# A change to a kernel

A Trainium2 kernel in Tile. Each change is traced through the code before it is run; then its result is given, and at the end why.

## The inputs

From the reference program:

~~~python
kernel_name = 'mk_seq_preln_d1_jaxref_r4_3aadac'
_drawn_inputs = setup_inputs
def setup_inputs(seed: int=0):
    np.random.seed(seed)
    _w = jnp.asarray
    def _L0_attn_setup():
        import jax, jax.numpy as jnp
        import numpy as np
        B, S, D = (4, 256, 512)
        H, G = (16, 2)
        HD = D // H
        def rotate_half(x):
            x1, x2 = (x[..., :x.shape[-1] // 2], x[..., x.shape[-1] // 2:])
            return jnp.concatenate([-x2, x1], axis=-1)
        key = jax.random.key(seed)
        ks = jax.random.split(key, 9)
        scale = 0.02
        return {'x': jax.random.normal(ks[0], (B, S, D), jnp.float32), 'wq': jax.random.normal(ks[1], (D, D), jnp.float32) * scale, 'bq': jnp.zeros((D,), jnp.float32), 'wk': jax.random.normal(ks[2], (D, G * HD), jnp.float32) * scale, 'bk': jnp.zeros((G * HD,), jnp.float32), 'wv': jax.random.normal(ks[3], (D, G * HD), jnp.float32) * scale, 'bv': jnp.zeros((G * HD,), jnp.float32), 'wo': jax.random.normal(ks[4], (D, D), jnp.float32) * scale, 'bo': jnp.zeros((D,), jnp.float32)}
    _L0_attn_in = _L0_attn_setup()
    def _L0_ffn_setup():
        import jax, jax.numpy as jnp
        import numpy as np
        E4M3_MAX = 448.0
        def _quant_e4m3(t):
            amax = jnp.max(jnp.abs(t)).astype(jnp.float32)
            scale = jnp.maximum(amax / E4M3_MAX, 1e-12)
            fp8 = (t.astype(jnp.float32) / scale).astype(jnp.float8_e4m3fn)
            return (fp8, scale)
        def _scaled_mm(a_fp8, b_fp8, sa, sb):
            acc = jnp.matmul(a_fp8.astype(jnp.float32), b_fp8.astype(jnp.float32))
            return (acc * (sa * sb)).astype(jnp.bfloat16)
        key = jax.random.key(seed)
        k1, k2 = jax.random.split(key)
        x = jax.random.normal(k1, (4, 512, 512), dtype=jnp.bfloat16)
        weight = (jax.random.normal(k2, (512, 512), dtype=jnp.bfloat16) * 0.02).astype(jnp.bfloat16)
        return {'x': x, 'weight': weight}
    _L0_ffn_in = _L0_ffn_setup()
    _d = {'L0_attn_x': _L0_attn_in['x'], 'L0_attn_wq': _L0_attn_in['wq'], 'L0_attn_bq': _L0_attn_in['bq'], 'L0_attn_wk': _L0_attn_in['wk'], 'L0_attn_bk': _L0_attn_in['bk'], 'L0_attn_wv': _L0_attn_in['wv'], 'L0_attn_bv': _L0_attn_in['bv'], 'L0_attn_wo': _L0_attn_in['wo'], 'L0_attn_bo': _L0_attn_in['bo'], 'L0_ffn_weight': _L0_ffn_in['weight']}
    _x0 = _d['L0_attn_x']
    _d['L0_attn_x'] = jax.random.normal(jax.random.fold_in(jax.random.key(seed), 1), (2, 2048, 512), dtype=_x0.dtype)
    del _x0
    return _d
def setup_inputs(seed=0):
    import zlib
    import numpy as np
    out = dict(_drawn_inputs(seed))
    spreads = {'L0_attn_bq': (0.0, 0.8),
     'L0_attn_bk': (0.0, 0.8),
     'L0_attn_bv': (0.0, 0.1),
     'L0_attn_bo': (0.0, 0.1)}
    factors = {'L0_attn_wq': 8.0, 'L0_attn_wk': 8.0, 'L0_attn_wv': 8.0}
    for name, (base, spread) in spreads.items():
        noise = np.random.default_rng([zlib.crc32(name.encode()), seed]).standard_normal(out[name].shape)
        drawn = base * np.exp(spread * noise) if base else spread * noise
        out[name] = jnp.asarray(drawn.astype(out[name].dtype))
    for name, factor in factors.items():
        out[name] = (out[name] * factor).astype(out[name].dtype)
    return out
~~~

## The kernel

This version passes the check below. Lines that stand in the diff are not repeated here, as marked.

~~~python
from contextlib import ExitStack
import concourse.bass as bass
import concourse.tile as tile
from concourse import bass_isa, mybir
from concourse._compat import with_exitstack
from concourse.masks import make_identity
F32 = mybir.dt.float32
F32R = mybir.dt.float32r
BF16 = mybir.dt.bfloat16
U32 = mybir.dt.uint32
AF = mybir.ActivationFunctionType
ALU = mybir.AluOpType
AX = mybir.AxisListType
P = 128
HEADS = 16
GROUPS = 2
HD = 32
TB = 512
NT = TB // P
EPS = 1e-5
E4M3_MAX = 448.0
@with_exitstack
def preln_attn_fp8_ffn_kernel(
    ctx: ExitStack,
    tc: tile.TileContext,
    x: bass.AP,
    wq: bass.AP,
    bq: bass.AP,
    wk: bass.AP,
    bk: bass.AP,
    wv: bass.AP,
    bv: bass.AP,
    wo: bass.AP,
    bo: bass.AP,
    w_ffn: bass.AP,
    cos_t: bass.AP,
    sin_t: bass.AP,
    rot_t: bass.AP,
    out: bass.AP,
):
    nc = tc.nc
    B, S, D = x.shape
    NB = S // TB
    NTS = S // P
    NKB = S // TB
    DC = D // P
    NBLK = B * NB
# ... lines 48 to 71 stand in the diff
        t = xpool.tile([P, NT, D], F32, tag="x", name=f"x_{name}_{n}")
        nc.sync.dma_start(t, x_in[n])
        return t
    x0 = load_x(0, "kv")
    wk_sb = const.tile([P, DC, KD], F32, tag="wk", name="wk_sb")
    nc.scalar.dma_start(wk_sb, wk.rearrange("(c p) n -> p c n", p=P))
    wv_sb = const.tile([P, DC, KD], F32, tag="wv", name="wv_sb")
    nc.scalar.dma_start(wv_sb, wv.rearrange("(c p) n -> p c n", p=P))
    rot_sb = const.tile([P, P], F32, tag="rot", name="rot_sb")
    nc.scalar.dma_start(rot_sb, rot_t)
    wq_sb = const.tile([P, DC, D], F32, tag="wq", name="wq_sb")
    nc.scalar.dma_start(wq_sb, wq.rearrange("(c p) n -> p c n", p=P))
    bq_sb = const.tile([P, DC], F32, tag="bq", name="bq_sb")
    bk_sb = const.tile([KD, 1], F32, tag="bk", name="bk_sb")
    with nc.allow_non_contiguous_dma(reason="biases onto partitions"):
        nc.scalar.dma_start(bq_sb, bq.rearrange("(c p) -> p c", p=P))
        nc.scalar.dma_start(bk_sb, bk.rearrange("(p o) -> p o", o=1))
    bv_sb = const.tile([P, KD], F32, tag="bv", name="bv_sb")
    nc.scalar.dma_start(bv_sb, bv.partition_broadcast(P))
    wo_sb = const.tile([P, DC, D], F32, tag="wo", name="wo_sb")
    nc.scalar.dma_start(wo_sb, wo.rearrange("(c p) n -> p c n", p=P))
    bo_sb = const.tile([P, D], F32, tag="bo", name="bo_sb")
    nc.scalar.dma_start(bo_sb, bo.partition_broadcast(P))
    ident = const.tile([P, P], F32, tag="ident", name="ident")
    make_identity(nc, ident)
    ident_bf = const.tile([P, P], BF16, tag="ident_bf", name="ident_bf")
    nc.vector.tensor_copy(ident_bf, ident)
    neg_half = const.tile([P, NT], F32, tag="neg_half", name="neg_half")
    nc.gpsimd.memset(neg_half, -0.5)
    ones = const.tile([P, HD], F32, tag="ones", name="ones")
    nc.gpsimd.memset(ones, 1.0)
    sel = const.tile([P, 4, P], F32R, tag="sel", name="sel")
# ... lines 104 to 121 stand in the diff
        nc.gpsimd.tensor_tensor(rstd, var, neg_half, ALU.pow)
    def quantized_scale(amax, scale, inv):
        whole = small.tile([P, 1], F32, tag="whole", name="whole")
        nc.gpsimd.partition_all_reduce(whole, amax, P, bass_isa.ReduceOp.max)
        nc.vector.tensor_scalar(scale, whole, 1.0 / E4M3_MAX, 1e-12, ALU.mult, ALU.max)
        nc.vector.reciprocal(inv, scale)
    def round_e4m3(dst, v, magic):
        nc.vector.tensor_scalar(
            magic.bitcast(U32), v.bitcast(U32), 0x7F800000, None, ALU.bitwise_and
        )
        nc.vector.tensor_scalar(magic, magic, 2.0**-6, 1.5 * 2.0**20, ALU.max, ALU.mult)
        nc.gpsimd.tensor_tensor(v, v, magic, ALU.add)
        nc.vector.tensor_tensor(dst, v, magic, ALU.subtract)
# ... lines 135 to 141 stand in the diff
    rstd1 = const.tile([P, NBLK, NT], F32, tag="rstd1", name="rstd1")
    def load_tables(n):
        blk = n % NB
        csb = cs.tile([P, 2, TB], F32, tag="cs", name=f"cs_{n}")
        nc.sync.dma_start(csb[:, 0, :], cos_t[:, blk * TB : (blk + 1) * TB])
# ... lines 147 to 153 stand in the diff
                xt[:, i, :],
                mean1[:, n, i : i + 1],
                rstd1[:, n, i : i + 1],
# ... lines 157 to 170 stand in the diff
        yield
        r = bank(f"r_{name}")
        nc.tensor.matmul(r[:rows], rot_sb[:rows, :rows], q[:rows], start=True, stop=True)
        u = t2(f"u_{name}")
        nc.vector.tensor_tensor(u[:rows], r[:rows], csb[:rows, 1, :], ALU.mult)
        nc.gpsimd.tensor_tensor(q[:rows], q[:rows], csb[:rows, 0, :], ALU.mult)
# ... lines 177 to 183 stand in the diff
        kS[0, g] = key_tile("kS", 0, g)
        dkS[0, g] = key_tile("dkS", 0, g)
        for b in range(1, B):
            for what, far in (("kS", kS_far), ("dkS", dkS_far)):
                far[b, g] = dram.tile(
                    [P, S], F32, tag=f"{what}_far_{b}_{g}", name=f"{what}_far_{b}_{g}"
                )
    def fetch_keys(what, b, g):
        near, far = (kS, kS_far) if what == "kS" else (dkS, dkS_far)
        near[b, g] = key_tile(what, b, g)
        nc.sync.dma_start(near[b, g].bitcast(F32), far[b, g])
    def project_kv(n, xt=None):
        b, blk = divmod(n, NB)
        if xt is None:
            xt = load_x(n, "kv")
            yield
            yield
        csb = load_tables(n)
        yield from layernorm_stats(xt, mean1[:, n, :], rstd1[:, n, :], f"1_{n}")
        yield
        xnT = wide.tile([P, DC, TB], F32, tag="xnT", name=f"xnT_kv_{n}")
        yield from normalized(n, xt, xnT, f"kv_{n}")
# ... lines 206 to 224 stand in the diff
                nc.tensor.matmul(
                    pv[:, :KD],
                    xnT[:, c, i * P : (i + 1) * P],
                    wv_sb[:, c, :],
                    start=(c == 0),
                    stop=(c == DC - 1),
                )
            nc.vector.tensor_tensor(
                vX[b][:, blk * NT + i, :, :],
                pv[:, :KD].rearrange("p (g d) -> p g d", g=GROUPS),
# ... lines 235 to 249 stand in the diff
                    part = (lo if r >= 2 else hi)[g * HD : (g + 1) * HD, :].bitcast(F32)
                    rows = slice(r * HD, (r + 1) * HD)
                    if b == 0:
                        nc.sync.dma_start(near[b, g][rows, cols].bitcast(F32), part)
                    else:
# ... lines 255 to 332 stand in the diff
    amax2 = const.tile([P, NBLK * NT], F32, tag="amax2", name="amax2")
    y_far = [
        dram.tile([P, NT, D], F32, tag=f"y_far_{n}", name=f"y_far_{n}") for n in range(NBLK)
# ... lines 336 to 357 stand in the diff
        yield from layernorm_stats(xt, mean2[:, n, :], rstd2[:, n, :], f"2_{n}")
        yield
        for i in range(NT):
            t = t2(f"xn2_{n}_{i}")
            nc.vector.tensor_scalar(
                t,
                xt[:, i, :],
                mean2[:, n, i : i + 1],
                rstd2[:, n, i : i + 1],
                ALU.subtract,
                ALU.mult,
            )
            nc.vector.tensor_reduce(
                amax2[:, n * NT + i : n * NT + i + 1], t, AX.X, ALU.max, apply_absolute_value=True
            )
            yield
# ... lines 374 to 390 stand in the diff
        quantized_scale(wmax1, w_scale, inv)
        yield
        for o in range(DC):
            v = t2(f"w_scaled_{o}")
            nc.vector.tensor_scalar(v, w[o], inv, None, ALU.mult)
            magic = t2(f"w_magic_{o}")
# ... lines 397 to 403 stand in the diff
            yield
# ... lines 405 to 440 stand in the diff
                next(queue[0])
# ... lines 442 to 570 stand in the diff
    x_inv = small.tile([P, 1], F32, tag="x_inv", name="x_inv")
    quantized_scale(xmax, x_scale, x_inv)
    y_scale = small.tile([P, 1], F32, tag="y_scale", name="y_scale")
    nc.vector.tensor_tensor(y_scale, x_scale, w_scale, ALU.mult)
    for n in range(NBLK):
        yt = wide.tile([P, NT, D], F32, tag="attn", name=f"y_{n}", bufs=2)
        nc.sync.dma_start(yt, y_far[n])
        for half in range(NT // 2):
            v = ppool.tile([P, 2, D], F32, tag="p", name=f"v8_{n}_{half}")
            magic = ppool.tile([P, 2, D], F32, tag="p", name=f"magic_{n}_{half}")
            xq = ppool.tile([P, 2, D], BF16, tag="p", name=f"xq_{n}_{half}")
            for h in range(2):
                i = 2 * half + h
                nc.vector.tensor_scalar(
                    v[:, h, :],
                    yt[:, i, :],
                    mean2[:, n, i : i + 1],
                    rstd2[:, n, i : i + 1],
                    ALU.subtract,
                    ALU.mult,
                )
            nc.vector.tensor_scalar(v, v, x_inv, None, ALU.mult)
            round_e4m3(xq, v, magic)
            for h in range(2):
                i = 2 * half + h
                tp = ps_s.tile([P, DC, P], BF16, tag="s", name=f"xtp_{n}_{i}")
                for c in range(DC):
# ... lines 598 to 604 stand in the diff
                    )
                y = w2.tile([P, D], BF16, tag="w2", name=f"y_{n}_{i}")
                nc.scalar.activation(y, py, AF.Copy, scale=y_scale)
                nc.gpsimd.tensor_tensor(yt[:, i, :], yt[:, i, :], y, ALU.add)
        nc.sync.dma_start(y_out[n], yt)
_INS = [
    "L0_attn_x",
    "L0_attn_wq",
    "L0_attn_bq",
    "L0_attn_wk",
    "L0_attn_bk",
    "L0_attn_wv",
    "L0_attn_bv",
    "L0_attn_wo",
    "L0_attn_bo",
    "L0_ffn_weight",
]
_OUTS = [((2, 2048, 512), "float32")]
def _tables(seq):
    import numpy as np
    exponent = np.arange(0, HD, 2, dtype=np.float32) / np.float32(HD)
    inv_freq = np.float32(1.0) / np.power(np.float64(2500), exponent).astype(np.float32)
    freqs = np.outer(inv_freq, np.arange(seq, dtype=np.float32)).astype(np.float32)
    freqs = np.tile(freqs, (P // (HD // 2), 1))
    rot = np.zeros((P, P), np.float32)
    for m in range(P):
        lower = m % HD < HD // 2
        rot[m + HD // 2 if lower else m - HD // 2, m] = -1.0 if lower else 1.0
    return {"cos": np.cos(freqs), "sin": np.sin(freqs), "rot": rot}
def kernel(**inputs):
    import numpy as _np
    import concourse.bacc as _bacc
    import concourse.tile as _tile
    from concourse import mybir as _mybir
    from concourse.bass_utils import run_bass_kernel_spmd as _run
    nc = _bacc.Bacc("TRN2", target_bir_lowering=False, num_devices=1)
    arrays, args = {}, []
    given = {name: inputs[name] for name in _INS}
    given.update(_tables(inputs["L0_attn_x"].shape[1]))
    for name, a in given.items():
        a = _np.ascontiguousarray(a)
        arrays[f"in_{name}_dram"] = a
        args.append(nc.dram_tensor(f"in_{name}_dram", a.shape, _mybir.dt.from_np(a.dtype), kind="ExternalInput").ap())
    for i, (shape, dtype) in enumerate(_OUTS):
        dt = _mybir.dt.from_np(_np.dtype(dtype))
        args.append(nc.dram_tensor(f"out_{i}_dram", shape, dt, kind="ExternalOutput").ap())
    with _tile.TileContext(nc) as tc:
        preln_attn_fp8_ffn_kernel(tc, *args)
    r = _run(nc, [arrays], core_ids=[0])
    return r.results[0]["out_0_dram"]
~~~

## The check

Each version is built for the chip and then run in the instruction-level simulator with its race detector on. The run must end, and the outputs must be finite and agree with the reference within bounds. A version can fail by a data race, a semaphore race, a deadlock, NaN or inf, wrong values, a read of memory that it has not written, or a refusal by the build. The simulator fills memory that was never written with NaN and refuses most reads of bytes that still belong to an earlier tile. Tile gives a tile its slot at its first write; tiles of one tag take their slots in the order in which the code first writes them, while other ready work may be reordered; a deadlock over slots is found when the kernel is built.

## Change 1, to the kernel above

~~~diff
--- before.py
+++ after.py
@@ -48,24 +48,41 @@
     QUADS = HEADS // 4
     KD = GROUPS * HD
     SCALE = 1.0 / HD
+    HB = 256
+    HT = HB // P
+    HALVES = TB // HB
+    ROUND = 4
+    ROUNDS = NTS // ROUND
+    LEAD = 3
     const = ctx.enter_context(tc.tile_pool(name="const", bufs=1))
     xpool = ctx.enter_context(tc.tile_pool(name="x", bufs=2))
     keys = ctx.enter_context(tc.tile_pool(name="keys", bufs=1))
     wide = ctx.enter_context(tc.tile_pool(name="wide", bufs=1))
-    ppool = ctx.enter_context(tc.tile_pool(name="p", bufs=6))
-    papool = ctx.enter_context(tc.tile_pool(name="pa", bufs=2))
+    ppool = ctx.enter_context(tc.tile_pool(name="p", bufs=8))
+    papool = ctx.enter_context(tc.tile_pool(name="pa", bufs=3))
     w2 = ctx.enter_context(tc.tile_pool(name="w2", bufs=6))
     cs = ctx.enter_context(tc.tile_pool(name="cs", bufs=1))
     small = ctx.enter_context(tc.tile_pool(name="small", bufs=4))
     dram = ctx.enter_context(tc.tile_pool(name="dram", bufs=1, space=bass.MemoryType.DRAM))
+    ps_t = ctx.enter_context(tc.tile_pool(name="ps_t", bufs=1, space=bass.MemoryType.PSUM))
     ps_s = ctx.enter_context(tc.tile_pool(name="ps_s", bufs=2, space=bass.MemoryType.PSUM))
-    ps_t = ctx.enter_context(tc.tile_pool(name="ps_t", bufs=2, space=bass.MemoryType.PSUM))
     ps_av = ctx.enter_context(tc.tile_pool(name="ps_av", bufs=1, space=bass.MemoryType.PSUM))
-    ps_sum = ctx.enter_context(tc.tile_pool(name="ps_sum", bufs=1, space=bass.MemoryType.PSUM))
+    ps_work = ctx.enter_context(tc.tile_pool(name="ps_work", bufs=1, space=bass.MemoryType.PSUM))
     def t2(name, dtype=F32):
         return w2.tile([P, TB], dtype, tag="w2", name=name)
-    def bank(name):
-        return ps_s.tile([P, TB], F32, tag="s", name=name)
+    spread = [0]
+    def bank(name, dtype=F32):
+        shape = [P, TB * 4 // mybir.dt.size(dtype)] if dtype != F32 else [P, TB]
+        if attending[0]:
+            return ps_work.tile(shape, dtype, tag="work", name=name)
+        spread[0] += 1
+        kind = spread[0] % 4
+        if kind < 2:
+            return ps_t.tile([P, TB], F32, tag="EO"[kind], name=name)
+        if kind == 2:
+            return ps_work.tile([P, TB], F32, tag="work", name=name)
+        return ps_av.tile([P, TB], F32, tag="av", name=name)
+    attending = [False]
     x_in = x.rearrange("b (n t p) d -> (b n) p t d", t=NT, p=P)
     y_out = out.rearrange("b (n t p) d -> (b n) p t d", t=NT, p=P)
     def load_x(n, name):
@@ -104,18 +121,16 @@
     nc.gpsimd.memset(sel.bitcast(F32), 0.0)
     for j in range(4):
         nc.gpsimd.memset(sel[j * HD : j * HD + 2, j, :].bitcast(F32), -1.0)
-    mrows = []
-    for k in range(2):
-        t = const.tile([P, TB], F32R, tag=f"mrow{k}", name=f"mrow{k}")
-        nc.gpsimd.memset(t.bitcast(F32), 0.0)
-        mrows.append(t)
+    mrow = const.tile([P, HB], F32R, tag="mrow", name="mrow")
+    nc.gpsimd.memset(mrow.bitcast(F32), 0.0)
     def layernorm_stats(src, mean, rstd, name):
         stats = small.tile([P, NT, 6], F32, tag="stats", name=f"stats_{name}")
         mv = small.tile([P, NT, 2], F32, tag="mv", name=f"mv_{name}")
         for i in range(NT):
             nc.vector.bn_stats(stats[:, i, :], src[:, i, :])
             nc.vector.bn_aggr(mv[:, i, :], stats[:, i, :])
-            yield
+            if i % 2:
+                yield
         var = small.tile([P, NT], F32, tag="var", name=f"var_{name}")
         nc.vector.tensor_scalar(var, mv[:, :, 1], EPS, None, ALU.add)
         nc.vector.tensor_copy(mean, mv[:, :, 0])
@@ -135,7 +150,7 @@
     def halves(src, rows, name):
         hi = t2(f"hi_{name}", F32R)
         lo = t2(f"lo_{name}", F32R)
-        nc.gpsimd.tensor_copy(hi[:rows], src)
+        nc.scalar.copy(hi[:rows], src)
         nc.gpsimd.tensor_tensor(lo[:rows], src, hi[:rows].bitcast(F32), ALU.subtract)
         return hi, lo
     mean1 = const.tile([P, NBLK, NT], F32, tag="mean1", name="mean1")
@@ -147,7 +162,7 @@
         nc.sync.dma_start(csb[:, 1, :], sin_t[:, blk * TB : (blk + 1) * TB])
         return csb
     def normalized(n, xt, xnT, name):
-        for i in range(NT):
+        def normalize(i):
             xn = t2(f"xn_{name}_{i}")
             nc.vector.tensor_scalar(
                 xn,
@@ -157,14 +172,24 @@
                 ALU.subtract,
                 ALU.mult,
             )
-            yield
+            return xn
+        xn = normalize(0)
+        yield
+        for i in range(NT):
+            ahead = normalize(i + 1) if i + 1 < NT else None
             tp = bank(f"tp_{name}_{i}")
             for c in range(DC):
                 nc.tensor.transpose(tp[:, c * P : (c + 1) * P], xn[:, c * P : (c + 1) * P], ident)
             nc.scalar.copy(
                 xnT[:, :, i * P : (i + 1) * P], tp.rearrange("p (c t) -> p c t", c=DC)
             )
-        yield
+            xn = ahead
+            yield
+    def product(dst, lhs, rhs):
+        for c in range(DC):
+            nc.tensor.matmul(dst, lhs(c), rhs(c), start=(c == 0), stop=(c == DC - 1))
+            if c < DC - 1:
+                yield
     def rope(dst, src, bias, rows, csb, name):
         q = t2(f"q_{name}")
         nc.scalar.activation(q[:rows], src[:rows], AF.Identity, bias=bias)
@@ -177,7 +202,7 @@
         nc.gpsimd.tensor_tensor(dst, u[:rows], q[:rows], ALU.add)
         yield
     kS, dkS, kS_far, dkS_far, vX = {}, {}, {}, {}, {}
-    k_before = {}
+    kx = const.tile([KD, HB + TB], F32, tag="kx", name="kx")
     def key_tile(what, b, g):
         return keys.tile([P, S], F32R, tag=f"{what}{g}", name=f"{what}_{b}_{g}")
     for g in range(GROUPS):
@@ -206,19 +231,12 @@
         if b not in vX:
             vX[b] = wide.tile([P, NTS, GROUPS, HD], F32, tag="vX", name=f"vX_{b}", bufs=2)
         pk = bank(f"pk_{n}")
-        for c in range(DC):
-            nc.tensor.matmul(
-                pk[:KD], wk_sb[:, c, :], xnT[:, c, :], start=(c == 0), stop=(c == DC - 1)
-            )
-        kx = wide.tile([KD, P + TB], F32, tag="kx", name=f"kx_{n}")
+        yield from product(pk[:KD], lambda c: wk_sb[:, c, :], lambda c: xnT[:, c, :])
         if blk == 0:
-            nc.gpsimd.memset(kx[:, :P], 0.0)
+            nc.gpsimd.memset(kx[:, :HB], 0.0)
         else:
-            nc.gpsimd.tensor_copy(kx[:, :P], k_before.pop(b))
-        yield from rope(kx[:, P:], pk, bk_sb, KD, csb, f"k_{n}")
-        if blk < NB - 1:
-            k_before[b] = small.tile([KD, P], F32, tag="k_before", name=f"k_before_{n}", bufs=1)
-            nc.gpsimd.tensor_copy(k_before[b], kx[:, TB:])
+            nc.gpsimd.tensor_copy(kx[:, :HB], kx[:, TB:])
+        yield from rope(kx[:, HB:], pk, bk_sb, KD, csb, f"k_{n}")
         for i in range(NT):
             pv = bank(f"pv_{n}_{i}")
             for c in range(DC):
@@ -235,15 +253,14 @@
                 bv_sb.rearrange("p (g d) -> p g d", g=GROUPS),
                 ALU.add,
             )
-            if i % 2:
-                yield
+            yield
         cols = slice(blk * TB, (blk + 1) * TB)
         for what, near, far in (("k", kS, kS_far), ("dk", dkS, dkS_far)):
             if what == "k":
-                src = kx[:, P:]
+                src = kx[:, HB:]
             else:
                 src = t2(f"dk_{n}")[:KD]
-                nc.gpsimd.tensor_tensor(src, kx[:, P:], kx[:, :TB], ALU.subtract)
+                nc.gpsimd.tensor_tensor(src, kx[:, HB:], kx[:, :TB], ALU.subtract)
             hi, lo = halves(src, KD, f"{what}_{n}")
             for g in range(GROUPS):
                 for r in range(4):
@@ -255,78 +272,74 @@
                         nc.sync.dma_start(far[b, g][rows, cols], part)
             yield
     q_raw = {}
-    def project_q(n, xt=None):
-        if xt is None:
-            xt = load_x(n, "q")
-            csb = load_tables(n)
-            yield
-            yield
-        else:
-            csb = load_tables(n)
+    def project_q(n):
+        xt = load_x(n, "q")
+        csb = load_tables(n)
+        yield
+        yield
         xnT = wide.tile([P, DC, TB], F32, tag="xnT", name=f"xnT_q_{n}")
         yield from normalized(n, xt, xnT, f"q_{n}")
         q = wide.tile([P, QUADS, TB], F32, tag="q", name=f"q_{n}", bufs=2)
         for m in range(QUADS):
             pq = bank(f"pq_{n}_{m}")
-            for c in range(DC):
-                nc.tensor.matmul(
-                    pq,
-                    wq_sb[:, c, m * P : (m + 1) * P],
-                    xnT[:, c, :],
-                    start=(c == 0),
-                    stop=(c == DC - 1),
-                )
-                if c == 1:
-                    yield
+            yield from product(
+                pq, lambda c, m=m: wq_sb[:, c, m * P : (m + 1) * P], lambda c: xnT[:, c, :]
+            )
             yield from rope(q[:, m, :], pq, bq_sb[:, m : m + 1], P, csb, f"q_{n}_{m}")
         q_raw[n] = q
-    units = [(n, quad) for n in range(NBLK) for quad in range(QUADS)]
+    quads = [(n, quad) for n in range(NBLK) for quad in range(QUADS)]
+    units = [(k, half) for k in range(len(quads)) for half in range(HALVES)]
     qst = {}
-    def stack_queries(u):
-        n, quad = units[u]
+    def stack_queries(k):
+        n, quad = quads[k]
         hi, lo = halves(q_raw[n][:, quad, :], P, f"q_{n}_{quad}")
-        qst[u] = []
+        qst[k] = []
         for j in range(4):
-            t = wide.tile([P, TB], F32R, tag=f"qst{j}", name=f"qst_{u}_{j}", bufs=3)
+            t = wide.tile([P, TB], F32R, tag=f"qst{j}", name=f"qst_{k}_{j}", bufs=2)
             for r in range(4):
                 part = (lo if r % 2 else hi)[j * HD : (j + 1) * HD, :].bitcast(F32)
                 nc.sync.dma_start(t[r * HD : (r + 1) * HD, :].bitcast(F32), part)
-            qst[u].append(t)
-    def group(u):
-        return units[u][1] // (QUADS // GROUPS)
-    parts = {}
-    def scores_for_maxima(u, order):
-        b = units[u][0] // NB
-        part = small.tile([P, NT, 4, NKB], F32, tag="part", name=f"part_{u}", bufs=2)
-        parts[u] = part
-        for i, kb, j in order:
-            s = bank(f"s_{u}_{i}_{kb}_{j}")
-            nc.tensor.matmul(
-                s,
-                qst[u][j][:, i * P : (i + 1) * P],
-                kS[b, group(u)][:, kb * TB : (kb + 1) * TB],
-                start=True,
-                stop=True,
-            )
-            nc.vector.tensor_reduce(part[:, i, j, kb : kb + 1], s, AX.X, ALU.max)
-            yield
+            qst[k].append(t)
+    def batch(k):
+        return quads[k][0] // NB
+    def group(k):
+        return quads[k][1] // (QUADS // GROUPS)
+    def scores_for_maxima():
+        for u, (k, half) in enumerate(units):
+            part = small.tile([P, HT, 4, NKB], F32, tag="part", name=f"part_{u}", bufs=3)
+            for i in range(HT):
+                for kb in range(NKB):
+                    for j in range(4):
+                        s = ps_s.tile([P, TB], F32, tag="s", name=f"s_{u}_{i}_{kb}_{j}")
+                        at = (half * HT + i) * P
+                        nc.tensor.matmul(
+                            s,
+                            qst[k][j][:, at : at + P],
+                            kS[batch(k), group(k)][:, kb * TB : (kb + 1) * TB],
+                            start=True,
+                            stop=True,
+                        )
+                        nc.vector.tensor_reduce(part[:, i, j, kb : kb + 1], s, AX.X, ALU.max)
+                        if j == 1:
+                            yield u
+                    if (i, kb) == (HT - 1, NKB - 1):
+                        mview = mrow.rearrange("p (i j r) -> p i j r", i=HT, j=4)
+                        mx = small.tile([P, HT, 4], F32, tag="mx", name=f"mx_{u}")
+                        nc.vector.tensor_reduce(mx, part, AX.X, ALU.max)
+                        nc.vector.tensor_copy(mview[:, :, :, 0], mx)
+                        nc.vector.tensor_tensor(
+                            mview[:, :, :, 1], mx, mview[:, :, :, 0].bitcast(F32), ALU.subtract
+                        )
+                    yield u
     maxima = {}
     def gather_maxima(u):
-        mrow = mrows[u % 2]
-        mview = mrow.rearrange("p (i j r) -> p i j r", i=NT, j=4)
-        mx = small.tile([P, NT, 4], F32, tag="mx", name=f"mx_{u}")
-        nc.vector.tensor_reduce(mx, parts.pop(u), AX.X, ALU.max)
-        nc.vector.tensor_copy(mview[:, :, :, 0], mx)
-        nc.vector.tensor_tensor(
-            mview[:, :, :, 1], mx, mview[:, :, :, 0].bitcast(F32), ALU.subtract
-        )
         tp = bank(f"mtp_{u}")
-        for i in range(NT):
+        for i in range(HT):
             nc.tensor.transpose(
                 tp[:, i * P : (i + 1) * P], mrow[:, i * P : (i + 1) * P].bitcast(F32), ident
             )
-        mT = wide.tile([P, TB], F32R, tag="mT", name=f"mT_{u}")
-        nc.scalar.copy(mT, tp)
+        mT = wide.tile([P, HB], F32R, tag="mT", name=f"mT_{u}")
+        nc.scalar.copy(mT, tp[:, :HB])
         maxima[u] = mT
     mean2 = const.tile([P, NBLK, NT], F32, tag="mean2", name="mean2")
     rstd2 = const.tile([P, NBLK, NT], F32, tag="rstd2", name="rstd2")
@@ -336,22 +349,14 @@
     ]
     def finish_block(n, attn):
         xt = load_x(n, "res")
-        for _ in range(9):
+        for _ in range(2):
             yield
         for i in range(NT):
             nc.gpsimd.tensor_tensor(xt[:, i, :], xt[:, i, :], bo_sb, ALU.add)
-        for i in range(NT):
             po = bank(f"po_{n}_{i}")
-            for c in range(DC):
-                nc.tensor.matmul(
-                    po,
-                    attn[:, c, i * P : (i + 1) * P],
-                    wo_sb[:, c, :],
-                    start=(c == 0),
-                    stop=(c == DC - 1),
-                )
-                if c == 1:
-                    yield
+            yield from product(
+                po, lambda c, i=i: attn[:, c, i * P : (i + 1) * P], lambda c: wo_sb[:, c, :]
+            )
             nc.vector.tensor_tensor(xt[:, i, :], po, xt[:, i, :], ALU.add)
             yield
         nc.sync.dma_start(y_far[n], xt)
@@ -374,17 +379,17 @@
     w_scale = const.tile([P, 1], F32, tag="w_scale", name="w_scale")
     wT = const.tile([P, DC, D], BF16, tag="wT", name="wT")
     def prepare_weight():
-        w = [w2.tile([P, D], BF16, tag="w2", name=f"w_ffn_{o}") for o in range(DC)]
+        w_all = xpool.tile([P, DC, D], BF16, tag="x", name="w_ffn")
+        w = [w_all[:, o, :] for o in range(DC)]
         wmax = small.tile([P, DC], F32, tag="wmax", name="wmax")
-        w_rows = w_ffn.rearrange("(c p) k -> c p k", p=P)
-        for o in range(DC):
-            nc.sync.dma_start(w[o], w_rows[o])
+        nc.sync.dma_start(w_all, w_ffn.rearrange("(c p) k -> p c k", p=P))
         yield
         yield
         for o in range(DC):
             nc.vector.tensor_reduce(
                 wmax[:, o : o + 1], w[o], AX.X, ALU.max, apply_absolute_value=True
             )
+            yield
         wmax1 = small.tile([P, 1], F32, tag="wmax1", name="wmax1")
         nc.vector.tensor_reduce(wmax1, wmax, AX.X, ALU.max)
         inv = const.tile([P, 1], F32, tag="winv", name="winv")
@@ -397,7 +402,7 @@
             round_e4m3(w[o], v, magic)
             yield
             yield
-            tp = ps_s.tile([P, DC, P], BF16, tag="s", name=f"wtp_{o}")
+            tp = ps_work.tile([P, DC, P], BF16, tag="work", name=f"wtp_{o}")
             for c in range(DC):
                 nc.tensor.transpose(tp[:, c, :], w[o][:, c * P : (c + 1) * P], ident_bf)
             nc.scalar.copy(wT[:, :, o * P : (o + 1) * P], tp)
@@ -405,36 +410,19 @@
     def run(steps):
         for _ in steps:
             pass
-    straight = [(i, kb, j) for kb in range(NKB) for i in range(NT) for j in range(4)]
-    by_rows = [(i, kb, j) for i in range(NT) for kb in range(NKB) for j in range(4)]
     run(project_kv(0, x0))
     run(project_q(0))
     stack_queries(0)
-    stack_queries(1)
-    first = scores_for_maxima(0, straight)
     for n in range(1, NB):
         run(project_kv(n))
-        for _ in range(NT * 4):
-            next(first)
-    run(first)
+    stack_queries(1)
+    scores = scores_for_maxima()
+    for _ in range(HT * NKB * 2):
+        next(scores)
     gather_maxima(0)
-    attns = {}
+    attending[0] = True
     queue = []
-    closing = []
     attn_of = {}
-    def enqueue(u):
-        n, quad = units[u]
-        blk = n % NB
-        if quad == 0 and n > 0:
-            queue.append(finish_block(n - 1, attn_of.pop(n - 1)))
-        if quad == 1 and n + 1 < NBLK:
-            queue.append(project_q(n + 1))
-        if n < NB and (u % 4 == 2 or u == 0) and u != NB * QUADS - 2:
-            later = NB + (0 if u == 0 else u // 4 + 1)
-            if later < NBLK:
-                queue.append(project_kv(later))
-        if u == NB * QUADS + 6:
-            queue.append(prepare_weight())
     def work():
         while queue:
             try:
@@ -442,129 +430,146 @@
                 return
             except StopIteration:
                 queue.pop(0)
-    def finish_heads(u, attn, av, sums):
-        n, quad = units[u]
-        nc.scalar.copy(attn[:, quad, :], av)
-        yield
-        yield
-        yield
-        inv = t2(f"inv_{u}")
-        nc.scalar.copy(inv, sums)
-        yield
-        for k in range(4):
-            piece = slice(k * P, (k + 1) * P)
-            nc.vector.reciprocal(inv[:, piece], inv[:, piece])
-            yield
-        nc.gpsimd.tensor_tensor(attn[:, quad, :], attn[:, quad, :], inv, ALU.mult)
-    behind = []
-    clock = 0
-    def values(u, kc, probs, av):
-        g = group(u)
-        b = units[u][0] // NB
-        for j in range(4):
-            nc.tensor.matmul(
-                av[j * HD : (j + 1) * HD, :],
-                vX[b][:, kc, g, :],
-                probs[j // 2][:, j % 2, :],
-                start=(kc == 0),
-                stop=(kc == NTS - 1),
-                tile_position=(0, j * HD),
-            )
-    def add_sums(kc, pair, sums):
-        for j in range(4):
-            nc.tensor.matmul(
-                sums[j * HD : (j + 1) * HD, :],
-                ones,
-                pair[j // 2][:, j % 2, :],
-                start=(kc == 1),
-                stop=(kc == NTS - 1),
-                tile_position=(0, j * HD),
-            )
+    def enqueue(u):
+        k, half = units[u]
+        n, quad = quads[k]
+        if half == 0 and quad == 0:
+            if n + 1 < NBLK:
+                queue.append(project_q(n + 1))
+            if NB + n < NBLK:
+                queue.append(project_kv(NB + n))
+            if n == NB:
+                queue.append(prepare_weight())
+        if half == 0:
+            if k + 1 < len(quads) and k + 1 not in qst:
+                while quads[k + 1][0] not in q_raw:
+                    work()
+                stack_queries(k + 1)
+            b = batch(k)
+            if b + 1 < B and n == (b + 1) * NB - 1:
+                if quad == 2:
+                    fetch_keys("kS", b + 1, 0)
+                    fetch_keys("dkS", b + 1, 0)
+            if b > 0 and n == b * NB and quad == 0:
+                fetch_keys("kS", b, 1)
+                fetch_keys("dkS", b, 1)
     finishing = []
-    for u, (n, quad) in enumerate(units):
-        b = n // NB
-        if quad == 0:
-            attn_of[n] = wide.tile([P, QUADS, TB], F32, tag="attn", name=f"attn_{n}", bufs=2)
-        enqueue(u)
-        if b + 1 < B:
-            left = (b + 1) * NB * QUADS - u
-            if left == 3:
-                fetch_keys("kS", b + 1, 0)
-            elif left == 2:
-                fetch_keys("dkS", b + 1, 0)
-            elif left == 1:
-                fetch_keys("kS", b + 1, 1)
-        if b > 0 and u == b * NB * QUADS:
-            fetch_keys("dkS", b, 1)
-        steps = scores_for_maxima(u + 1, by_rows) if u + 1 < len(units) else iter(())
-        g = group(u)
-        av = ps_av.tile([P, TB], F32, tag="av", name=f"av_{u}")
-        sums = ps_sum.tile([P, TB], F32, tag="sum", name=f"sums_{u}")
-        T = [ps_t.tile([P, 2, TB], F32, tag="t", name=f"T_{u}_{h}") for h in range(2)]
-        for j in range(4):
-            nc.tensor.matmul(
-                T[j // 2][:, j % 2, :], sel[:, j, :], maxima[u], start=True, stop=True
-            )
-        probs_before = None
-        for kc in range(NTS):
-            next(steps, None)
-            next(steps, None)
-            if kc in (0, 4, 8, 12):
-                next(steps, None)
-            probs = []
-            for h in range(2):
-                for j in range(2 * h, 2 * h + 2):
-                    nc.tensor.matmul(
-                        T[h][:, j % 2, :],
-                        dkS[b, g][:, kc * P : (kc + 1) * P],
-                        qst[u][j],
-                        start=False,
-                        stop=True,
-                        skip_group_check=True,
-                    )
-                p = ppool.tile([P, 2, TB], F32, tag="p", name=f"p_{u}_{kc}_{h}")
-                nc.scalar.activation(p, T[h], AF.Exp, scale=SCALE)
-                probs.append(p)
-            next(steps, None)
-            next(steps, None)
-            if kc == NTS - 1:
-                run(steps)
-                if u + 1 < len(units):
-                    gather_maxima(u + 1)
-            else:
-                if kc == 8 and u + 2 < len(units):
-                    while units[u + 2][0] not in q_raw:
+    def finish_heads(u, avs):
+        k, half = units[u]
+        n, quad = quads[k]
+        both = w2.tile([P, 2, HB], F32, tag="w2", name=f"both_{u}")
+        nc.scalar.copy(both, avs)
+        yield
+        for c in range(HB // P):
+            piece = both[:, 1, c * P : (c + 1) * P]
+            nc.vector.reciprocal(piece, piece)
+            yield
+        nc.gpsimd.tensor_tensor(
+            attn_of[n][:, quad, half * HB : (half + 1) * HB], both[:, 0, :], both[:, 1, :], ALU.mult
+        )
+        if quad == QUADS - 1 and half == HALVES - 1:
+            queue.append(finish_block(n, attn_of.pop(n)))
+    def step_finishing():
+        for f in list(finishing):
+            if next(f, "end") == "end":
+                finishing.remove(f)
+    def columns(u, chunks, probs, pairs, avs):
+        k, half = units[u]
+        for kc, p in zip(chunks, probs):
+            for j in range(4):
+                nc.tensor.matmul(
+                    avs[j * HD : (j + 1) * HD, 0, :],
+                    vX[batch(k)][:, kc, group(k), :],
+                    p[:, j, :],
+                    start=(kc == 0),
+                    stop=(kc == NTS - 1),
+                    tile_position=(0, j * HD),
+                    skip_group_check=True,
+                )
+        for i, pa in enumerate(pairs):
+            for j in range(4):
+                nc.tensor.matmul(
+                    avs[j * HD : (j + 1) * HD, 1, :],
+                    ones,
+                    pa[:, j, :],
+                    start=False,
+                    stop=(chunks[-1] == NTS - 1 and i == len(pairs) - 1),
+                    tile_position=(0, j * HD),
+                    skip_group_check=True,
+                )
+    def add_pair(u, kc, a, b):
+        pa = papool.tile([P, 4, HB], F32, tag="pa", name=f"pa_{u}_{kc}")
+        nc.gpsimd.tensor_tensor(pa, a, b, ALU.add)
+        return pa
+    def close_round(before):
+        u, r, chunks, probs, pairs = before
+        if r == 0:
+            avs_of[u] = ps_av.tile([P, 2, HB], F32, tag="av", name=f"avs_{u}")
+        columns(u, chunks, probs, pairs, avs_of[u])
+        if r == ROUNDS - 1:
+            f = finish_heads(u, avs_of.pop(u))
+            next(f)
+            finishing.append(f)
+    avs_of = {}
+    before = None
+    with tc.manual_schedule():
+        for _ in range(LEAD):
+            next(scores)
+        for u, (k, half) in enumerate(units):
+            n, quad = quads[k]
+            if half == 0 and quad == 0:
+                attn_of[n] = wide.tile(
+                    [P, QUADS, TB], F32, tag="attn", name=f"attn_{n}", bufs=2
+                )
+            enqueue(u)
+            banks = [
+                ps_t.tile([P, 4, HB], F32, tag="EO"[parity], name=f"T_{u}_{parity}")
+                for parity in range(2)
+            ]
+            for r in range(ROUNDS):
+                chunks = list(range(r * ROUND, (r + 1) * ROUND))
+                probs, pairs = [], []
+                for slot, kc in enumerate(chunks):
+                    T = banks[kc % 2]
+                    if kc < 2:
+                        for j in range(4):
+                            nc.tensor.matmul(
+                                T[:, j, :],
+                                sel[:, j, :],
+                                maxima[u],
+                                start=(j % 2 == 0),
+                                stop=True,
+                                skip_group_check=True,
+                            )
+                    for j in range(4):
+                        nc.tensor.matmul(
+                            T[:, j, :],
+                            dkS[batch(k), group(k)][:, kc * P : (kc + 1) * P],
+                            qst[k][j][:, half * HB : (half + 1) * HB],
+                            start=False,
+                            stop=True,
+                            skip_group_check=True,
+                        )
+                    p = ppool.tile([P, 4, HB], F32, tag="p", name=f"p_{u}_{kc}")
+                    nc.scalar.activation(p, T, AF.Exp, scale=SCALE)
+                    probs.append(p)
+                    next(scores, None)
+                    step_finishing()
+                    if slot == 1:
+                        pairs.append(add_pair(u, kc, *probs[:2]))
+                    if slot in (1, 2) or (slot == 3 and n < NB):
                         work()
-                    stack_queries(u + 2)
-                work()
-            for item in [f for f in behind if f[0] <= clock]:
-                item[1]()
-                behind.remove(item)
-            behind.append((clock + 1, lambda a=(u, kc, probs, av): values(*a)))
-            if kc % 2:
-                pair = []
-                for h in range(2):
-                    pa = papool.tile([P, 2, TB], F32, tag="pa", name=f"pa_{u}_{kc}_{h}")
-                    nc.gpsimd.tensor_tensor(pa, probs_before[h], probs[h], ALU.add)
-                    pair.append(pa)
-                behind.append((clock + 3, lambda a=(kc, pair, sums): add_sums(*a)))
-            probs_before = probs
-            for f in list(finishing):
-                if f[0] <= clock and next(f[1], "end") == "end":
-                    finishing.remove(f)
-            clock += 1
-        finishing.append((clock, finish_heads(u, attn_of[n], av, sums)))
-    while behind or finishing:
-        for item in [f for f in behind if f[0] <= clock]:
-            item[1]()
-            behind.remove(item)
-        for f in list(finishing):
-            if f[0] <= clock and next(f[1], "end") == "end":
-                finishing.remove(f)
-        clock += 1
-    while queue:
-        work()
-    run(finish_block(NBLK - 1, attn_of.pop(NBLK - 1)))
+                    if r == ROUNDS - 1 and slot == 3 and u + 1 < len(units):
+                        gather_maxima(u + 1)
+                if before is not None:
+                    close_round(before)
+                pairs.append(add_pair(u, kc, *probs[2:]))
+                before = (u, r, chunks, probs, pairs)
+        close_round(before)
+        while finishing:
+            step_finishing()
+        while queue:
+            work()
     xmax = small.tile([P, 1], F32, tag="xmax", name="xmax")
     nc.vector.tensor_reduce(xmax, amax2, AX.X, ALU.max)
     x_scale = small.tile([P, 1], F32, tag="x_scale", name="x_scale")
@@ -598,7 +603,7 @@
                     nc.tensor.transpose(tp[:, c, :], xq[:, h, c * P : (c + 1) * P], ident_bf)
                 xqT = w2.tile([P, DC, P], BF16, tag="w2", name=f"xqT_{n}_{i}")
                 nc.scalar.copy(xqT, tp)
-                py = ps_t.tile([P, D], F32, tag="t", name=f"py_{n}_{i}")
+                py = ps_t.tile([P, D], F32, tag="EO"[i % 2], name=f"py_{n}_{i}")
                 for c in range(DC):
                     nc.tensor.matmul(
                         py, xqT[:, c, :], wT[:, c, :], start=(c == 0), stop=(c == DC - 1)
~~~

### Trace

1. The diff, hunk by hunk.
 - Pools: `ppool` 6 to 8, `papool` 2 to 3. PSUM becomes `ps_t` (tags E and O), `ps_s` (2 slots), `ps_av`, `ps_work` (1 slot). `bank()` picks E, O, work or av before `attending`, and only tag "work" after.
 - `mrow`: one [P, 256] tile instead of two. `layernorm_stats` yields twice.
 - `halves`: the hi copy moves to ScalarE. `normalized` works one ahead; `product` is a new generator yielding between matmuls.
 - `kx`: a constant [64, 768] tile, key lag 256.
 - `project_q`, `stack_queries` (`qst` bufs 2), one `scores_for_maxima` generator, `gather_maxima` through `bank`.
 - `finish_block` and `prepare_weight`: `product`, `w_all` in xpool tag "x", `wtp` in tag "work".
 - Main loop: half units of 256 queries under `tc.manual_schedule()`, rounds of 4 chunks, `avs` holding values and sums in one bank.
 - Tail: `py` on tags E and O.

2. PSUM space. T is [P, 4, 256] fp32 = 4096 B, 2 banks, for E and for O: 4. `s` 2, `av` 1, `work` 1. Total 8 of 8. It fits. SBUF: p +8 KiB, pa +4 KiB, qst -8 KiB (4 tags x 2 KiB), mrow -3 KiB, mT -1 KiB. Growth is about zero.

3. Flags in T. j = 0, 1 lie in one bank, j = 2, 3 in the next. `start=(j % 2 == 0)` clears the bank at j = 0; j = 1 then meets clear bits and overwrites. The Trainium skill's PSUM page states this: without `first_mm` a clear bit means overwrite. The dkS matmuls then add. With lag 256 and `banks[kc % 2]`, kc adds k[kc] - k[kc-2] to the bank holding kc-2. `kx[:, HB:]` minus `kx[:, :TB]` is that lag. Correct.

4. Flags in `avs`. kc = 0 with `start` clears the whole bank in quadrant j; the sums half has `start=False` and its first matmul comes after the values of chunks 0 to 3. Its bits are clear, so it overwrites, then adds. Correct.

5. `mrow` with one copy. Each unit has 2 x 4 x 2 = 16 yields, and the main loop takes 16 per unit with 3 of lead. Unit u+1's maxima land at kc = 12 of unit u, and `gather_maxima(u + 1)` follows at kc = 15, before unit u+2 writes them. Rows r of 2 to 31 stay zero from the memset. Closed.

6. p and pa slots. Before `close_round` of round r, 4 + 4 p tiles live: 8 slots. For pa: two of round r and one of r+1: 3 slots. Both are exactly enough. `avs_u` is first written at the end of round 1, after `nc.scalar.copy(both, avs)` of unit u-1 at the end of round 0. Closed.

7. `qst` with 2 slots: `stack_queries(k + 1)` at unit 2k replaces k-1, whose last matmuls lie in unit 2k-1. Scores need qst[k+1] only from kc = 13 of unit 2k. Closed.

8. Far keys: at unit 28 (n = 3, quad 2) the fetch needs `project_kv(7)` issued. Yields: `project_q` 2 + 5 + 4 x (3 + 2) = 27. `project_kv` 2 + 2 + 1 + 5 + 3 + 2 + 4 + 2 = 21. Units 24 to 27 give 4 x 12 = 48 calls. 27 + 21 = 48, and the last yield follows the dk DMAs. It closes with no margin. `attn_5` reuses `attn_3`: n = 4 offers 64 calls, and the `po` reads end around 27 + 19 + 18 = 64, while `attn_5` is first written about 11 calls later. Closed.

9. The single "work" slot. Question: is a tile of tag "work" ever open across a yield when another one is first written? `product` does
`nc.tensor.matmul(dst, lhs(c), rhs(c), ...)` then `if c < DC - 1: yield`.
So `pq = bank(...)` stays open over three yields; it is last read by the `nc.scalar.activation(q[:rows], src[:rows], ...)` in `rope`, on the fourth call. All background generators are in one FIFO, so they do not collide with each other. But `gather_maxima` is outside the queue and runs `tp = bank(f"mtp_{u}")`, the same tag, bufs = 1, at kc = 15 of each unit.

10. Trace the phases from u = 0. `enqueue(0)` queues `project_q(1)` and `project_kv(4)`; qst[1] exists, so no extra calls. Each unit with n < 4 makes 3 x 4 = 12 calls.
 - Calls 1, 2: load yields. Call 3: first normalise. Calls 4 to 7: the four `tp` banks, each opened and copied out in one call.
 - Call 8: pq_1_0, c = 0. Calls 9, 10: c = 1, 2. Call 11: c = 3 and the activation. Call 12: `r`, used and read.
 - Unit 0 ends after call 12: nothing open, `mtp_1` is safe.
 - m = 1: calls 13 to 17. m = 2: 18 to 22. m = 3: call 23 is c = 0, call 24 is c = 1.
 - Unit 1 ends after call 24. `gather_maxima(2)` runs now, after `work()` in the same slot. pq_1_3 has had two of four matmuls.

11. Consequence. `mtp_2`'s first transpose needs the only "work" slot, held by pq_1_3. Its release depends on all accessors: matmuls c = 2, 3 and the rope activation, which the code writes in calls 25 and 26, in unit 2. Those matmuls sit after the mtp transposes on TensorE, which the skill states keeps matmuls in program order. Unit 2's T matmuls also need `maxima[2]` and stand between them.

12. Could the later matmuls be moved ahead? They depend only on xnT and wq, so a freely reordering scheduler could issue them first. The loop is inside `with tc.manual_schedule():`, whose body is not printed; its name and the hand-placed steps point to the written order being kept. Under that order the transposes wait on something behind them on the same queue: a cycle.

13. Remaining places. `hi` on ScalarE writes F32R, as `nc.scalar.copy(mT, ...)` does. GpSimd operands (`pa`, `both`, `attn`) are SBUF. `w_all` in tag "x" is held by one generator only. The w2 tiles alive together stay below 6: `both` spans about one background call. `kx` is copied from columns 512 to 767 to 0 to 255 without overlap. Nothing else fails.

14. Weighing. Arithmetic, flags and space hold. The one fault is the "work" slot: pq_1_3 open at the end of unit 1 while `mtp_2` asks for it. It is certain if written order is kept, and would vanish only if instructions in the block may be reordered. The forecast is a deadlock over slots found at build.

Verdict before the run: it deadlocks (chance of passing: 24 in 100).

### Result

The version deadlocked.

~~~text
DeadlockException: Deadlock detected!
Tile pa_1_15_1599 (needed by I-1600, InstTensorTensor from kernel.py::502) is waiting for a slot of tag 'pa' of pool 'pa' (bufs=3); all of that tag's slots are held by pa_1_11_1504, pa_1_13_1535, pa_1_9_1449.
Tile mtp_2_1570 (needed by I-1571, InstMatmult from kernel.py::338) is waiting for a slot of tag 'work' of pool 'ps_work' (bufs=1); all of that tag's slots are held by pq_1_3_1555.
If the tiles on a line above must be live at the same time, raise bufs= for their tag or give some of them another tag.
  line 656, in kernel: with _tile.TileContext(nc) as tc:
~~~

## Trying a fix

Steps 9 to 11 found it: `mtp_2_1570` waits for the only "work" slot, held by `pq_1_3_1555`. The "pa" line follows from it: `pa_1_15_1599` needs a slot of `pa_1_9_1449` or `pa_1_11_1504`, whose sum matmuls queue behind the blocked transposes.

~~~diff
--- before.py
+++ after.py
@@ -334,5 +334,5 @@
     maxima = {}
     def gather_maxima(u):
-        tp = bank(f"mtp_{u}")
+        tp = ps_s.tile([P, TB], F32, tag="s", name=f"mtp_{u}")
         for i in range(HT):
             nc.tensor.transpose(
~~~

Every score tile of tag "s" is reduced before its generator yields, so whatever holds a slot is released by instructions already written. The transposes and their copy also stand together. In the main loop tag "work" is then left to one FIFO of generators. PSUM stays at 8 banks. The remaining risk is a later fault that unit 1 hid, above all the fetch at unit 28, which rests on exactly 48 calls; recounting agrees, so passing is likely. Chance of passing: 83 in 100.

The patched version passed the check.

The run confirms that with `mtp` on tag "s" nothing else in the schedule deadlocks, and that the fetch at unit 28 finds its keys written. The patch cures the fault for the check and keeps the half units and rounds. It gives up only private room: the transposes share the two score slots. In the main loop no other printed opener of "work" stands outside the queue. The patched version was not run on a chip.

## Why change 1 failed

The message gives the rule that decides the case: a tile waits until a slot of its tag is free. Where each engine keeps its written order, the instructions that free that slot must not stand behind the waiting one on its engine, nor depend on it. Here the two remaining matmuls of `pq_1_3` stand behind the waiting transposes on TensorE. Before the change, `bank` took tag "s" of `ps_s` with two slots. A projection left open across a yield held one. The other served the score tiles, each reduced before its generator yields, and so could be freed for the transposes of `gather_maxima`.

On a chip. The build stops while the instructions are being ordered, so no program exists and nothing reaches a chip.

The trace in hindsight. Steps 9 to 11 decided it, and their counts of calls agree with the printed code.

Step 12 rested on a guess, that `tc.manual_schedule()` keeps written order; the deadlock fits it. The message's pa wait was not forecast, but step 6's count of 3 slots stands, since the pa tiles that had to be freed first were held by blocked matmuls. The pass of the patched version supports steps 6 to 8 and 13 for this check; the margins in step 8 were not run separately.

To carry over. When generators yield while a tile is open, between its first write and its last access, count the calls to each place outside their queue that opens the same tag. Check that a slot is free there, or can be freed by instructions that neither stand behind that place on its engine nor depend on it.
